# A change to a kernel

A Trainium2 kernel in raw Bass. Each change is traced through the code before it is run; then its result is given, and at the end why.

## The inputs

From the reference program:

~~~python
kernel_name = 'mk_seq_preln_d1_jaxref_r8_cb44a8'
~~~

The reference program's inputs, by name, type and shape:

~~~text
L0_attn_x: float32 [4, 1024, 128]
L0_attn_Wq: float32 [128, 128]
L0_attn_bq: float32 [128]
L0_attn_Wk: float32 [128, 128]
L0_attn_bk: float32 [128]
L0_attn_Wv: float32 [128, 128]
L0_attn_bv: float32 [128]
L0_attn_Wo: float32 [128, 128]
L0_attn_bo: float32 [128]
L0_attn_m: float32 [16]
L0_ffn_router_w: float32 [16, 128]
L0_ffn_gate_up_proj: float32 [16, 128, 256]
L0_ffn_down_proj: float32 [16, 128, 128]
L0_ffn_shared_gate_w: float32 [512, 128]
L0_ffn_shared_up_w: float32 [512, 128]
L0_ffn_shared_down_w: float32 [128, 512]
~~~

## The kernel

This version passes the check below. Parts that the changes do not touch are left out, as marked.

~~~python
from contextlib import ExitStack
import numpy as np
import concourse.bass as bass
from concourse import mybir
ALU = mybir.AluOpType
ACT = mybir.ActivationFunctionType
AX = mybir.AxisListType
F32 = mybir.dt.float32
F32R = mybir.dt.float32r
I32 = mybir.dt.int32
P = 128
def build_block(nc, x, Wq, bq, Wk, bk, Wv, bv, Wo, bo, m, router_w, gate_up, down, shared_gate, shared_up,
                shared_down, out):
    B, S, D = x.shape
    HEADS = m.shape[0]
    HD = D // HEADS
    E, _, F2 = gate_up.shape
    F = F2 // 2
    SF = shared_gate.shape[0]
    T = B * S
    NT = T // P
    TB = S // P
    Q = 4
    NQ = NT // Q
    QB = TB // Q
    KC = SF // P
    NG = -(-(NT + E - 1) // Q)
    SLOTS = NG * Q
    QKV = 3 * D
    W = D + 1
    QRING = 2
    RING = 3
    EPS = 1e-5
    C1 = 2
# ... lines 35 to 41 left out
    assert D == P and F == P and QB == 2 and NG == 12 and KC == 4 and E * REG < FAR
# ... lines 43 to 46 left out
    with ExitStack() as ctx:
        def sb(name, shape, dt=F32):
            return ctx.enter_context(nc.sbuf_tensor(name, shape, dt))
        def sem(name):
            return ctx.enter_context(nc.semaphore(name))
# ... lines 52 to 57 stand in the diff
        nm2 = sb("nm2", [P, NT])
        st2 = sb("st2", [P, NT, 6])
        mv2 = sb("mv2", [P, NT, 2])
        rs2 = sb("rs2", [P, NT])
        w_o = sb("w_o", [P, D])
        ident = sb("ident", [P, P])
        before = sb("before", [P, P])
# ... lines 65 to 71 left out
        rwT = sb("rwT", [P, E])
# ... lines 73 to 106 left out
        with ExitStack() as attention:
            def sb_a(name, shape, dt=F32):
                return attention.enter_context(nc.sbuf_tensor(name, shape, dt))
# ... lines 110 to 116 stand in the diff
            vkm = sb_a("vkm", [P, 2, D])
            wb = sb_a("wb", [P, 2, D])
            w_qkv = sb_a("w_qkv", [P, QKV])
            b_qkv = sb_a("b_qkv", [P, QKV])
            center = sb_a("center", [P, P])
            w_c = sb_a("w_c", [P, QKV])
            m_col = sb_a("m_col", [P, 1])
            m_tmp = sb_a("m_tmp", [P, 4])
            head_mask = sb_a("head_mask", [P, D])
            rw_in = sb_a("rw_in", [E, D])
# ... lines 127 to 135 left out
        xg = sb("xg", [P, SLOTS, W])
# ... lines 137 to 139 left out
        esc = sb("esc", [P, SLOTS])
        xgT = sb("xgT", [P, 2, Q * P])
        eg_act = sb("eg_act", [P, 2, Q, F])
        e_act = sb("e_act", [P, 2, Q, F])
# ... lines 144 to 146 left out
        bank = [ctx.enter_context(nc.psum_tensor(f"bank{i}", [P, 512], F32)) for i in range(4)]
        pair = ctx.enter_context(nc.psum_tensor("quad_banks", [P, 4, 512], F32))
        ps_xT, ps_qy, ps_vk, ps_log = bank
# ... lines 150 to 152 left out
        ld_x = [sem(f"ld_x{c}") for c in range(NQ)]
        ld_wg, ld_wd, ld_m = sem("ld_wg"), sem("ld_wd"), sem("ld_m")
        ld_b, ld_bo, ld_wo, ld_wa, ld_ws = sem("ld_b"), sem("ld_bo"), sem("ld_wo"), sem("ld_wa"), sem("ld_ws")
        k_col, k_id, k_pool, k_ids = sem("k_col"), sem("k_id"), sem("k_pool"), sem("k_ids")
        z_done, zero_st = sem("z_done"), sem("zero_st")
        dch = sem("dch")
        ach = sem("ach")
        m_step = sem("m_step")
        var1, std1, rstd1 = sem("var1"), sem("std1"), sem("rstd1")
        center_rdy, wc_mm, wc_rdy, bo_rdy = sem("center_rdy"), sem("wc_mm"), sem("wc_rdy"), sem("bo_rdy")
        xT_mm, xT_sb = sem("xT_mm"), sem("xT_sb")
        qkv_mm, qkv_sb, sq_done = sem("qkv_mm"), sem("qkv_sb"), sem("sq_done")
        ssum, floored, nrm, rn_rdy = sem("ssum"), sem("floored"), sem("nrm"), sem("rn_rdy")
        v_rdy, q_rdy = sem("v_rdy"), sem("q_rdy")
        vk_mm, vkm_rdy, wb_mm, wb_rdy = sem("vk_mm"), sem("vkm_rdy"), sem("wb_mm"), sem("wb_rdy")
        qT_mm, qT_sb, y_mm, x1_rdy = sem("qT_mm"), sem("qT_sb"), sem("y_mm"), sem("x1_rdy")
        var2, std2, rstd2, h_rdy = sem("var2"), sem("std2"), sem("rstd2"), sem("h_rdy")
        su_mm, su_cp, su_lo, log_mm = sem("su_mm"), sem("su_cp"), sem("su_lo"), sem("log_mm")
        hT_hi_rdy, hT_rdy = sem("hT_hi_rdy"), sem("hT_rdy")
        cnt_rdy, seen_rdy, base_mm, pos_rdy = sem("cnt_rdy"), sem("seen_rdy"), sem("base_mm"), sem("pos_rdy")
        tot_mm, cols_rdy, cols_mm, table_rdy = sem("tot_mm"), sem("cols_rdy"), sem("cols_mm"), sem("table_rdy")
        scat = [sem("scat0"), sem("scat1")]
# ... lines 175 to 181 stand in the diff
        y_st = [sem(f"y_st{i}") for i in range(YRING)]
        y_row_rdy = sem("y_row_rdy")
        back = [sem("back0"), sem("back1")]
        fin, out_st = sem("fin"), sem("out_st")
# ... lines 186 to 202 stand in the diff
        def slot_values(which, g, engine, top):
            _, vals = nc.values_load_multi_w_load_instructions(
                table_cols[0:1, which * SLOTS + g * Q:which * SLOTS + g * Q + Q], engines=(engine,), min_val=0,
# ... lines 206 to 208 left out
        def _(sp):
            for c in range(NQ):
                sp.dma_start(xres[:, Q * c:Q * c + Q, :], x_rows[:, Q * c:Q * c + Q, :]).then_inc(ld_x[c], 16)
# ... lines 212 to 226 left out
            def load(g):
# ... lines 228 to 232 left out
                for j in range(Q):
                    sp.dma_start(xg[:, g * Q + j, :], x_slots[bass.ds(first[j], P), :]).then_inc(xg_ld[g], 16)
# ... lines 235 to 249 left out
        def _(pool):
# ... lines 251 to 265 left out
            g.affine_select(out=head_mask[:], in_=head_mask[:], compare_op=ALU.is_ge, fill=0.0, base=0,
                            pattern=[[-HD, HEADS], [0, HD]], channel_multiplier=1).then_inc(k_pool, 1)
# ... lines 268 to 274 left out
            g.affine_select(out=head_mask[:], in_=head_mask[:], compare_op=ALU.is_ge, fill=0.0, base=HD - 1,
                            pattern=[[HD, HEADS], [0, HD]], channel_multiplier=-1).then_inc(k_pool, 1)
# ... lines 277 to 285 left out
            def scale_heads(c, col, r_col, done):
                pool.wait_ge(rn_rdy, c + 1)
                v = qkv[:, c % QRING, :, col:col + D].rearrange("p j (n d) -> p j n d", d=HD)
                r = rn[:, c % 2, :, r_col:r_col + HEADS].unsqueeze(3).broadcast_to([P, Q, HEADS, HD])
# ... lines 290 to 296 stand in the diff
                if c >= 1:
                    pool.wait_ge(seen_rdy, c)
                g.tensor_tensor(seen[:, c + 1], seen[:, c], incl[:, c % 2, :, Q - 1], ALU.add).then_inc(seen_rdy, 1)
            def scatter(c):
                pool.wait_ge(pos_rdy, c + 1)
                for t in tiles(c):
                    if t >= 2:
# ... lines 304 to 330 stand in the diff
            for t in range(NT):
                if t >= 2:
                    pool.wait_ge(back[t % 2], 16 * (t // 2))
                g.indirect_dma_start(out=h_rows[:, t, 0:D], out_offset=None, in_=y_slots,
# ... lines 335 to 337 left out
        def _(act):
            a = nc.scalar
            act.dma_start(m_col[:], m.unsqueeze(1).broadcast_to([HEADS, HD])).then_inc(ld_m, 16)
            for dst, src in ((w_qkv[:, 0:D], Wq), (w_qkv[:, D:2 * D], Wk), (w_qkv[:, 2 * D:QKV], Wv)):
                act.dma_start(dst, src).then_inc(ld_wa, 16)
            act.wait_ge(xT_mm, turn_no["x", 0])
            a.copy(xT[:, 0], ps_xT[:]).then_inc(xT_sb, 1)
            act.wait_ge(ld_m, 16)
            act.wait_ge(k_col, 1)
            a.activation(m_tmp[:, 0:1], m_col[:], ACT.Exp, bias=zero_col[:], scale=-1.0).then_inc(ach, 1)
            act.wait_ge(m_step, 1)
            a.activation(m_tmp[:, 3:4], m_tmp[:, 2:3], ACT.Exp, bias=zero_col[:],
                         scale=-float(np.log(S))).then_inc(ach, 1)
            def std(dst, mv, var, done, c):
# ... lines 352 to 359 stand in the diff
                last.then_inc(h_rdy, 1)
            def xT_copy(c):
                act.wait_ge(xT_mm, turn_no["x", c])
# ... lines 363 to 376 stand in the diff
                    act.wait_ge(ssum, c)
                a.activation(sq[:], qkv[:, c % QRING, :, 0:2 * D], ACT.Square).then_inc(sq_done, 1)
            def head_norms(c):
                act.wait_ge(ssum, c + 1)
                a.activation(ss[:, c % 2], ss[:, c % 2], ACT.Relu, bias=floor_neg[:], scale=1.0).then_inc(floored, 1)
                if c >= 2:
                    act.wait_ge(q_rdy, c - 1)
                act.wait_ge(floored, c + 1)
                a.activation(rn[:, c % 2], ss[:, c % 2], ACT.Sqrt, bias=floor_col[:], scale=1.0).then_inc(nrm, 1)
            def qT_copy(c):
                act.wait_ge(qT_mm, c + 1)
                if c >= RING:
                    act.wait_ge(y_mm, c - RING + 1)
                a.copy(qT[:, c % RING], ps_qy[:]).then_inc(qT_sb, 1)
            def wb_copy(b):
                act.wait_ge(wb_mm, b + 1)
                if b >= 2:
                    act.wait_ge(y_mm, QB * (b - 1))
                a.copy(wb[:, b % 2], ps_vk[:, D:2 * D]).then_inc(wb_rdy, 1)
            def weights_hi(n):
                act.wait_ge(su_mm, n + 1)
                dst = (sgT[:, 0], suT[:, 0], sdT[:], rwT[:])[n]
                a.copy(dst, setup_bank[:, 0:dst.shape[1]]).then_inc(su_cp, 1)
            def silu_shared(n):
                act.wait_ge(s_gu_mm, n + 1)
                a.activation(sg_act[:, n % 2], pair[:, 2 * (n % 2)], ACT.Silu).then_inc(s_silu, 1)
            act.wait_ge(wc_mm, 1)
# ... lines 404 to 433 stand in the diff
                act.wait_ge(table_rdy, 1)
                first = slot_values(0, 1, mybir.EngineType.Activation, E * REG - P)
                act.wait_ge(zero_st, 16)
                for landed in scat:
                    act.wait_ge(landed, 16 * NT // 2)
                for j in range(Q):
                    act.dma_start(xg[:, Q + j, :], x_slots[bass.ds(first[j], P), :]).then_inc(xg_ld[1], 16)
            def score(g):
                act.wait_ge(logit_rdy, g + 1)
                here = slice(g * Q, g * Q + Q)
                a.activation(logit_silu[:, here], logit[:, here], ACT.Silu).then_inc(logit_act, 1)
            def turned_rows(g):
# ... lines 446 to 448 left out
                a.copy(xgT[:, g % 2], ps_gT[:]).then_inc(gT_sb, 1)
            def gate(g):
# ... lines 451 to 457 stand in the diff
                    act.wait_ge(y_st[g % YRING], 16 * (g // YRING))
                a.copy(yg[:, g % YRING], ps_yg[:].rearrange("p (j d) -> p j d", d=D)).then_inc(yg_rdy, 1)
# ... lines 460 to 463 left out
            for g in range(NG + 2):
                if g < NG:
                    gate(g)
                if g + 2 < NG:
                    score(g + 2)
                if g + 1 < NG:
# ... lines 470 to 475 stand in the diff
                act.wait_ge(fin, c + 1)
                act.dma_start(out_rows[:, Q * c:Q * c + Q, :], xres[:, Q * c:Q * c + Q, :]).then_inc(out_st, 16)
        @block.vector
        def _(dve):
            v = nc.vector
            links = [0]
            def link(ins):
# ... lines 483 to 498 stand in the diff
                v.reciprocal(rs1[:, t], rs1[:, t]).then_inc(rstd1, 1)
            def h_scales(c):
                t = slice(Q * c, Q * c + Q)
                dve.wait_ge(std2, c + 1)
                link(v.reciprocal(rs2[:, t], rs2[:, t]))
                v.scalar_tensor_tensor(out=nm2[:, t], in0=mv2[:, t, 0], scalar=-1.0, in1=rs2[:, t], op0=ALU.mult,
                                       op1=ALU.mult).then_inc(rstd2, 1)
            def take_qkv(c):
                if c == 0:
                    dve.wait_ge(ld_b, 16 * 3)
                dve.wait_ge(rstd1, c + 1)
                if c >= QRING:
                    dve.wait_ge(qT_mm, c - QRING + 1)
                    dve.wait_ge(vk_mm, c - QRING + 1)
                for j, t in enumerate(tiles(c)):
                    if j % 2 == 0:
                        dve.wait_ge(qkv_mm, 2 * c + j // 2 + 1)
                    last = v.scalar_tensor_tensor(out=qkv[:, c % QRING, j, :], in0=pair[:, j, 0:QKV],
                                                  scalar=rs1[:, t:t + 1], in1=b_qkv[:], op0=ALU.mult, op1=ALU.add)
                    if j % 2:
                        last.then_inc(qkv_sb, 1)
            def head_sums(c):
                dve.wait_ge(sq_done, c + 1)
                if c >= 2:
                    dve.wait_ge(nrm, c - 1)
                v.tensor_reduce(ss[:, c % 2], sq[:].rearrange("p j (n d) -> p j n d", d=HD), AX.X, ALU.add
                                ).then_inc(ssum, 1)
            def inv_norms(c):
                dve.wait_ge(nrm, c + 1)
                v.reciprocal(rn[:, c % 2], rn[:, c % 2]).then_inc(rn_rdy, 1)
            def mask_vk(b):
                dve.wait_ge(vk_mm, QB * (b + 1))
# ... lines 531 to 549 stand in the diff
                top = h_rows[:, Q * c:Q * c + Q, D]
                link(v.tensor_reduce(top, logits, AX.X, ALU.max))
                link(v.tensor_tensor(far[:], logits, top.unsqueeze(2).broadcast_to([P, Q, E]), ALU.is_lt))
                link(v.scalar_tensor_tensor(out=far[:], in0=far[:], scalar=FAR, in1=place_of[:], op0=ALU.mult,
                                            op1=ALU.add))
                link(v.tensor_reduce(near[:], far[:], AX.X, ALU.min))
                link(v.tensor_tensor(hot[:, c].rearrange("p e t -> p t e"), far[:],
                                     near[:].unsqueeze(2).broadcast_to([P, Q, E]), ALU.is_equal))
                if c >= 2:
                    dve.wait_ge(seen_rdy, c - 1)
                v.tensor_tensor_scan(incl[:, c % 2].rearrange("p e t -> p (e t)"),
                                     run_mask[:].rearrange("p e t -> p (e t)"),
                                     hot[:, c].rearrange("p e t -> p (e t)"), 0.0, ALU.mult, ALU.add).then_inc(cnt_rdy, 1)
            def place(c):
                dve.wait_ge(base_mm, c + 1)
                base = log_bank(c)[:, 128:128 + E]
                link(v.tensor_tensor(offs[:], incl[:, c % 2], base.unsqueeze(2).broadcast_to([P, E, Q]), ALU.add))
                link(v.tensor_tensor(offs[:], offs[:], hot[:, c], ALU.mult))
                link(v.tensor_reduce(rank[:], offs[:].rearrange("p e t -> p t e"), AX.X, ALU.add))
                v.tensor_tensor(pos[:, Q * c:Q * c + Q], rank[:], near[:], ALU.add).then_inc(pos_rdy, 1)
            def slot_table():
# ... lines 571 to 598 left out
            def act_shared(n):
                dve.wait_ge(s_silu, n + 1)
                if n >= 2:
                    dve.wait_ge(s_dn_mm, n - 1)
                v.tensor_tensor(s_act[:, n % 2], pair[:, 2 * (n % 2) + 1], sg_act[:, n % 2], ALU.mult
                                ).then_inc(s_act_rdy, 1)
            def add_shared(c):
                dve.wait_ge(s_dn_mm, (c + 1) * KC)
                r = xres[:, Q * c:Q * c + Q, :]
                v.tensor_tensor(r, ps_y[c % 2][:].rearrange("p (j d) -> p j d", d=D), r, ALU.add).then_inc(y_free, 1)
            def add_experts(c):
# ... lines 610 to 613 left out
                v.tensor_tensor(r, r, h_rows[:, Q * c:Q * c + Q, 0:D], ALU.add).then_inc(fin, 1)
            v.memset(zeros[:], 0.0).then_inc(z_done, 1)
            dve.wait_ge(k_id, 1)
            v.tensor_scalar(center[:], ident[:], -1.0 / D, None, ALU.add).then_inc(center_rdy, 1)
            v.tensor_copy(ones_r[:], ones[0:2, :])
            x_stats(0)
            dve.wait_ge(ach, 1)
            link(v.tensor_scalar(m_tmp[:, 1:2], m_tmp[:, 0:1], 1.0, None, ALU.add))
            v.reciprocal(m_tmp[:, 2:3], m_tmp[:, 1:2]).then_inc(m_step, 1)
            x_stats(1)
# ... lines 624 to 626 left out
            link(v.tensor_copy(bo_top[:], bo_in[:]))
            link(v.tensor_scalar(bo_top[:].bitcast(F32), bo_top[:].bitcast(F32), two_col[:], None, ALU.mult))
# ... lines 629 to 687 stand in the diff
                    dve.wait_ge(e_dn_mm, g - 1)
                v.tensor_copy(e_actT[:, g % 2], ps_aT[:]).then_inc(aT_sb, 1)
            def score(g):
                dve.wait_ge(xg_ld[g], 16 * Q)
                here = slice(g * Q, g * Q + Q)
                link(v.tensor_tensor(logit_inv[:, here], xg[:, here, D], xg[:, here, D], ALU.mult))
                link(v.tensor_scalar(logit_inv[:, here], logit_inv[:, here], TINY, APART, ALU.is_lt, ALU.mult))
                v.tensor_tensor(logit[:, here], logit_inv[:, here], xg[:, here, D], ALU.add).then_inc(logit_rdy, 1)
                dve.wait_ge(logit_rdy, g + 1)
                link(v.reciprocal(logit_inv[:, here], logit[:, here]))
                dve.wait_ge(logit_act, g + 1)
                v.tensor_tensor(esc[:, here], logit_silu[:, here], logit_inv[:, here], ALU.mult).then_inc(esc_rdy, 1)
# ... lines 700 to 719 left out
        def _(pe):
            te = nc.tensor
            pe.wait_ge(k_id, 1)
            def center_weights():
                pe.wait_ge(center_rdy, 1)
                pe.wait_ge(ld_wa, 16 * 3)
                te.matmul(pair[:, 0, 0:QKV], center[:], w_qkv[:], start=True, stop=True).then_inc(wc_mm, 1)
            def turn(src, kind, c):
                n = turn_no[kind, c]
                if kind == "x":
                    pe.wait_ge(ld_x[c], 16)
                else:
                    pe.wait_ge(h_rdy, c + 1)
                if n > 1:
                    pe.wait_ge(xT_sb, n - 1)
                for j, t in enumerate(tiles(c)):
                    last = te.transpose(ps_xT[:, P * j:P * j + P], src[:, t, 0:D], ident[:])
                last.then_inc(xT_mm, 1)
            def project(c):
                if c == 0:
                    pe.wait_ge(wc_rdy, 1)
                pe.wait_ge(xT_sb, turn_no["x", c])
                for j in range(Q):
                    if j % 2 == 0 and c >= 1:
                        pe.wait_ge(qkv_sb, 2 * (c - 1) + j // 2 + 1)
                    last = te.matmul(pair[:, j, 0:QKV], xT[:, c % 2, P * j:P * j + P], w_c[:], start=True, stop=True)
                    if j % 2:
                        last.then_inc(qkv_mm, 1)
            def v_by_k(c):
                b, h = divmod(c, QB)
                if h == 0 and b >= 1:
                    pe.wait_ge(wb_rdy, b)
                pe.wait_ge(v_rdy, c + 1)
                for j in range(Q):
                    last = te.matmul(ps_vk[:, 0:D], qkv[:, c % QRING, j, 2 * D:QKV], qkv[:, c % QRING, j, D:2 * D],
                                     start=(h == 0 and j == 0), stop=(h == QB - 1 and j == Q - 1))
                last.then_inc(vk_mm, 1)
            def fold_wo(b):
                if b == 0:
                    pe.wait_ge(ld_wo, 16)
                pe.wait_ge(vkm_rdy, b + 1)
# ... lines 761 to 780 stand in the diff
                                     start=False, stop=(j == Q - 1))
                last.then_inc(y_mm, 1)
            def split_product(out, lhs, rhs):
                te.matmul(out, lhs[:, 0], rhs[:, 0], start=True, stop=False)
# ... lines 785 to 799 stand in the diff
                pe.wait_ge(cnt_rdy, c + 1)
                to = log_bank(c)[:, 128:128 + E]
                mine = incl[:, c % 2, :, Q - 1]
                if c == 0:
                    te.matmul(to, before[:], mine, start=True, stop=True).then_inc(base_mm, 1)
                else:
                    te.matmul(to, before[:], mine, start=True, stop=False)
                    pe.wait_ge(seen_rdy, c)
                    te.matmul(to, ones[:], seen[:, c], start=False, stop=True).then_inc(base_mm, 1)
            def count_all():
                pe.wait_ge(seen_rdy, NQ)
                pe.wait_ge(pos_rdy, NQ)
                te.matmul(ps_vk[:, 160:160 + E], ones[:], seen[:, NQ], start=True, stop=True).then_inc(tot_mm, 1)
            def turn_table():
                pe.wait_ge(cols_rdy, 1)
                te.matmul(ps_vk[0:1, 256:256 + SLOTS], slot_cols[:, 0:1], ident[:, 0:SLOTS], start=True, stop=True)
                te.matmul(ps_vk[0:1, 256 + SLOTS:256 + 2 * SLOTS], slot_cols[:, 1:2], ident[:, 0:SLOTS], start=True,
                          stop=True).then_inc(cols_mm, 1)
            def turn_weights(n):
                if n == 0:
                    pe.wait_ge(ld_ws, 16 * 4)
                else:
                    pe.wait_ge(su_cp, n)
                    pe.wait_ge(su_lo, min(n, 2))
                if n == 3:
                    last = te.transpose(setup_bank[:, 0:E], rw_in[:], ident[0:E, 0:E])
                else:
                    for k in range(KC):
                        src = (sg_in[:, k, :], su_in[:, k, :], sd_in[:, P * k:P * k + P])[n]
                        last = te.transpose(setup_bank[:, P * k:P * k + P], src, ident[:])
                last.then_inc(su_mm, 1)
            def gate_up_shared(n):
                c, k = divmod(n, KC)
                pe.wait_ge(hT_rdy, c + 1)
                if n >= 2:
                    pe.wait_ge(s_act_rdy, n - 1)
                h = hT[:, :, 512 * c:512 * c + 512]
                split_product(pair[:, 2 * (k % 2)], sgT[:, :, P * k:P * k + P], h)
                split_product(pair[:, 2 * (k % 2) + 1], suT[:, :, P * k:P * k + P], h).then_inc(s_gu_mm, 1)
            def down_shared(n):
                c, k = divmod(n, KC)
                pe.wait_ge(s_act_rdy, n + 1)
                if k == 0:
                    pe.wait_ge(y_free, max(c, 1))
                for j in range(Q):
                    here = slice(P * j, P * j + P)
                    last = te.matmul(ps_y[c % 2][:, here], s_act[:, n % 2, here], sdT[:, D * k:D * k + D],
                                     start=(k == 0 and j == 0), stop=(k == KC - 1 and j == Q - 1))
                last.then_inc(s_dn_mm, 1)
# ... lines 849 to 904 stand in the diff
                    mm = te.transpose(ps_gT[:, P * j:P * j + P], xg[:, g * Q + j, 0:D], ident[:])
                mm.then_inc(gT_mm, 1)
            def gate_up_experts(g):
                cols = slot_values(1, g, mybir.EngineType.PE, (E - 1) * D)
                pe.wait_ge(gT_sb, g + 1)
                if g >= 2:
                    pe.wait_ge(e_act_rdy, g - 1)
                for j in range(Q):
                    mm = te.matmul(gate_up_banks(g % 2)[:, j, :], xgT[:, g % 2, P * j:P * j + P],
                                   gu_cols[:, bass.ds(cols[j] * 2, F2)], start=True, stop=True)
                mm.then_inc(e_gu_mm, 1)
                return cols
            def turn_act(g):
                pe.wait_ge(e_act_rdy, g + 1)
# ... lines 919 to 923 left out
            def down_experts(g, cols):
# ... lines 925 to 927 left out
                for j in range(Q):
                    here = slice(P * j, P * j + P)
# ... lines 930 to 935 left out
            pe.wait_ge(s_act_rdy, C1 * KC)
# ... lines 937 to 966 left out
~~~

## The check

Each version is built for the chip and then run in the instruction-level simulator with its race detector on. The run must end, and the outputs must be finite and agree with the reference within bounds. A version can fail by a data race, a semaphore race, a deadlock, NaN or inf, wrong values, a read of memory that it has not written, or a refusal by the build. The simulator fills memory that was never written with NaN and refuses most reads of bytes that still belong to an earlier tile.

## Change 1, to the kernel above

~~~diff
--- before.py
+++ after.py
@@ -52,6 +52,7 @@
         xres = sb("xres", [P, NT, D])
         h_rows = sb("h_rows", [P, NT, W])
         hT = sb("hT", [P, 2, T], F32R)
+        hT_full = sb("hT_full", [P, T])
         st1 = sb("st1", [P, NT, 6])
         mv1 = sb("mv1", [P, NT, 2])
         rs1 = sb("rs1", [P, NT])
@@ -110,7 +111,6 @@
             qkv = sb_a("qkv", [P, QRING, Q, QKV])
             sq = sb_a("sq", [P, Q, 2 * D])
             xT = sb_a("xT", [P, 2, Q * P])
-            hT_raw = sb_a("hT_raw", [P, 2, Q * P])
             qT = sb_a("qT", [P, RING, Q * P])
             ss = sb_a("ss", [P, 2, Q, 2 * HEADS])
             rn = sb_a("rn", [P, 2, Q, 2 * HEADS])
@@ -175,7 +175,7 @@
         s_gu_mm, s_silu, s_act_rdy, s_dn_mm = sem("s_gu_mm"), sem("s_silu"), sem("s_act_rdy"), sem("s_dn_mm")
         y_free = sem("y_free")
         xg_ld = [sem(f"xg_ld{g}") for g in range(NG)]
-        logit_rdy, logit_act, esc_rdy, xg_rdy = sem("logit_rdy"), sem("logit_act"), sem("esc_rdy"), sem("xg_rdy")
+        logit_rdy, logit_act, esc_rdy = sem("logit_rdy"), sem("logit_act"), sem("esc_rdy")
         gT_mm, gT_sb, e_gu_mm, e_silu, e_act_rdy = (
             sem("gT_mm"), sem("gT_sb"), sem("e_gu_mm"), sem("e_silu"), sem("e_act_rdy"))
         aT_mm, aT_sb, e_dn_mm, yg_rdy = sem("aT_mm"), sem("aT_sb"), sem("e_dn_mm"), sem("yg_rdy")
@@ -186,17 +186,15 @@
         block = ctx.enter_context(nc.Block())
         def tiles(c):
             return range(Q * c, Q * c + Q)
-        STEPS = NQ + 3
-        def live(c):
-            return 0 <= c < NQ
-        def attended(s):
-            return [c for c in range(NQ) if min(c + 3, NQ + 1) == s]
-        def turned(s):
-            return [c for c in range(NQ) if min(c + 4, NQ + 2) == s]
+        attended = [[], [], [], [0], [1], [2], [3], [4, 5]]
+        routed = [[], [], [], [], [0], [1], [2], [3]]
         turns = [("x", 0), ("x", 1)]
-        for s in range(1, STEPS):
-            turns += [("h", c) for c in turned(s)] + [("x", s + 1)] * live(s + 1)
+        for s in range(1, NQ):
+            turns += [("h", c) for c in routed[s]] + [("x", s + 1)] * (s + 1 < NQ)
+        turns += [("h", c) for c in range(4, NQ)]
         turn_no = {turn: n + 1 for n, turn in enumerate(turns)}
+        q_before = {c: s for s in range(NQ) for c in attended[s]} | {6: NQ, 7: NQ}
+        y_before = [sum(len(attended[s]) for s in range(c + 1)) for c in range(NQ)]
         table_cols = table[:].rearrange("o a n -> o (a n)")
         def gate_up_banks(par):
             return pair[:, 2 * par:2 * par + 2, :].rearrange("p a (b n) -> p (a b) n", b=2)
@@ -290,7 +288,7 @@
                 g.tensor_tensor(v, v, r, ALU.mult).then_inc(done, 1)
             def hT_lo(c):
                 pool.wait_ge(hT_hi_rdy, c + 1)
-                g.tensor_tensor(hT[:, 1, 512 * c:512 * c + 512], hT_raw[:, c % 2],
+                g.tensor_tensor(hT[:, 1, 512 * c:512 * c + 512], hT_full[:, 512 * c:512 * c + 512],
                                 hT[:, 0, 512 * c:512 * c + 512].bitcast(F32), ALU.subtract).then_inc(hT_rdy, 1)
             def count(c):
                 pool.wait_ge(cnt_rdy, c + 1)
@@ -304,27 +302,24 @@
                         pool.wait_ge(scat[t % 2], 16 * (t // 2))
                     g.indirect_dma_start(out=x_slots, out_offset=bass.IndirectOffsetOnAxis(ap=pos[:, t:t + 1], axis=0),
                                          in_=h_rows[:, t, :], in_offset=None).then_inc(scat[t % 2], 16)
-            for s in range(STEPS):
-                if live(s - 1):
-                    scale_heads(s - 1, 2 * D, HEADS, v_rdy)
-                    scale_heads(s - 1, 0, 0, q_rdy)
-                for c in turned(s):
-                    hT_lo(c)
-                if live(s - 5):
-                    count(s - 5)
-                if live(s - 6):
-                    scatter(s - 6)
-            scatter(STEPS - 6)
-            for c in range(STEPS - 5, NQ):
-                count(c)
-                scatter(c)
-            def score_rows(g_no):
-                pool.wait_ge(esc_rdy, g_no + 1)
-                here = slice(g_no * Q, g_no * Q + Q)
-                g.tensor_tensor(xg[:, here, 0:D], xg[:, here, 0:D],
-                                esc[:, here].unsqueeze(2).broadcast_to([P, Q, D]), ALU.mult).then_inc(xg_rdy, 1)
-            for g_no in range(NG):
-                score_rows(g_no)
+            for s in range(NQ):
+                scale_heads(s, 2 * D, HEADS, v_rdy)
+                scale_heads(s, 0, 0, q_rdy)
+                for c in routed[s]:
+                    count(c)
+                    scatter(c)
+            count(4)
+            scatter(4)
+            hT_lo(0)
+            count(5)
+            scatter(5)
+            count(6)
+            scatter(6)
+            count(7)
+            scatter(7)
+            hT_lo(1)
+            for c in range(2, NQ):
+                hT_lo(c)
             for stored in y_st:
                 pool.wait_ge(stored, 16 * NG // YRING)
             pool.wait_ge(y_row_rdy, 1)
@@ -352,8 +347,12 @@
                 t = slice(Q * c, Q * c + Q)
                 act.wait_ge(var, c + 1)
                 a.activation(dst[:, t], mv[:, t, 1], ACT.Sqrt, bias=eps_col[:], scale=1.0).then_inc(done, 1)
+            def x1_copy(c):
+                act.wait_ge(y_mm, c + 1)
+                a.copy(xres[:, Q * c:Q * c + Q, :], ps_qy[:].rearrange("p (j d) -> p j d", d=D)).then_inc(x1_rdy, 1)
             def norm_h(c):
                 act.wait_ge(rstd2, c + 1)
+                act.wait_ge(x1_rdy, c + 1)
                 for t in tiles(c):
                     last = a.activation(h_rows[:, t, 0:D], xres[:, t, :], ACT.Identity, bias=nm2[:, t:t + 1],
                                         scale=rs2[:, t:t + 1])
@@ -363,14 +362,12 @@
                 if c >= 2:
                     act.wait_ge(qkv_mm, 2 * (c - 1))
                 a.copy(xT[:, c % 2], ps_xT[:]).then_inc(xT_sb, 1)
+            def hT_raw(c):
+                act.wait_ge(xT_mm, turn_no["h", c])
+                a.copy(hT_full[:, 512 * c:512 * c + 512], ps_xT[:]).then_inc(xT_sb, 1)
             def hT_hi(c):
-                act.wait_ge(xT_mm, turn_no["h", c])
-                if c >= 2:
-                    act.wait_ge(hT_rdy, c - 1)
-                    act.wait_ge(log_mm, c - 1)
-                a.copy(hT_raw[:, c % 2], ps_xT[:]).then_inc(xT_sb, 1)
                 act.wait_ge(xT_sb, turn_no["h", c])
-                a.copy(hT[:, 0, 512 * c:512 * c + 512], hT_raw[:, c % 2]).then_inc(hT_hi_rdy, 1)
+                a.copy(hT[:, 0, 512 * c:512 * c + 512], hT_full[:, 512 * c:512 * c + 512]).then_inc(hT_hi_rdy, 1)
             def square(c):
                 act.wait_ge(qkv_sb, 2 * (c + 1))
                 if c >= 1:
@@ -404,30 +401,39 @@
             a.copy(w_c[:], pair[:, 0, 0:QKV]).then_inc(wc_rdy, 1)
             std(rs1, mv1, var1, std1, 0)
             xT_copy(1)
-            for s in range(STEPS):
-                if live(s + 1):
+            for s in range(NQ):
+                if s + 1 < NQ:
                     std(rs1, mv1, var1, std1, s + 1)
-                for c in turned(s):
-                    hT_hi(c)
+                for c in routed[s]:
+                    hT_raw(c)
+                if s >= 1:
+                    qT_copy(s - 1)
                 if 1 <= s < 5:
                     weights_hi(s - 1)
-                if live(s):
-                    square(s)
-                if live(s - 1):
-                    qT_copy(s - 1)
-                if attended(s):
-                    std(rs2, mv2, var2, std2, attended(s)[0])
-                if s >= 1 and live(s + 1):
+                square(s)
+                if s >= 1 and s + 1 < NQ:
                     xT_copy(s + 1)
-                if live(s):
-                    head_norms(s)
-                if attended(s):
-                    norm_h(attended(s)[0])
-                if s == NQ + 1:
-                    std(rs2, mv2, var2, std2, NQ - 1)
-                    norm_h(NQ - 1)
-                if live(s - 1) and (s - 1) % 2:
-                    wb_copy((s - 1) // 2)
+                head_norms(s)
+                if s >= 2 and s % 2 == 0:
+                    wb_copy(s // 2 - 1)
+                for c in attended[s]:
+                    x1_copy(c)
+                    std(rs2, mv2, var2, std2, c)
+                    norm_h(c)
+                if s in (6, 7):
+                    hT_hi(s - 6)
+            hT_raw(4)
+            qT_copy(7)
+            wb_copy(3)
+            x1_copy(6)
+            std(rs2, mv2, var2, std2, 6)
+            hT_raw(5)
+            norm_h(6)
+            x1_copy(7)
+            std(rs2, mv2, var2, std2, 7)
+            hT_raw(6)
+            norm_h(7)
+            hT_raw(7)
             for n in range(C1 * KC):
                 silu_shared(n)
             def load_second():
@@ -451,7 +457,11 @@
                 act.wait_ge(e_gu_mm, g + 1)
                 if g >= 2:
                     act.wait_ge(e_act_rdy, g - 1)
-                a.activation(eg_act[:, g % 2], gate_up_banks(g % 2)[:, :, 0:F], ACT.Silu).then_inc(e_silu, 1)
+                act.wait_ge(esc_rdy, g + 1)
+                for j in range(Q):
+                    last = a.activation(eg_act[:, g % 2, j], gate_up_banks(g % 2)[:, j, 0:F], ACT.Silu,
+                                        scale=esc[:, g * Q + j:g * Q + j + 1])
+                last.then_inc(e_silu, 1)
             def take_y(g):
                 act.wait_ge(e_dn_mm, g + 1)
                 if g >= YRING:
@@ -470,6 +480,8 @@
                     turned_rows(g + 1)
                 if g >= 2:
                     take_y(g - 2)
+                if 1 <= g < 1 + NQ - C1:
+                    hT_hi(C1 + g - 1)
             for n in range(C1 * KC, NQ * KC):
                 silu_shared(n)
             for c in range(1, NQ, 2):
@@ -483,16 +495,16 @@
                 links[0] += 1
                 ins.then_inc(dch, 1)
                 dve.wait_ge(dch, links[0])
-            def stats(c, st, mv, done):
-                for t in tiles(c):
-                    last = v.bn_stats(st[:, t, :], xres[:, t, :])
+            def stats(c, st, mv, done, rows):
+                for j, t in enumerate(tiles(c)):
+                    last = v.bn_stats(st[:, t, :], rows[:, j, :])
                 link(last)
                 for t in tiles(c):
                     last = v.bn_aggr(mv[:, t, :], st[:, t, :])
                 last.then_inc(done, 1)
             def x_stats(c):
                 dve.wait_ge(ld_x[c], 16)
-                stats(c, st1, mv1, var1)
+                stats(c, st1, mv1, var1, xres[:, Q * c:Q * c + Q, :])
             def x_scales(c):
                 t = slice(Q * c, Q * c + Q)
                 dve.wait_ge(std1, c + 1)
@@ -531,19 +543,16 @@
                 if b >= 2:
                     dve.wait_ge(wb_mm, b - 1)
                 v.tensor_tensor(vkm[:, b % 2], ps_vk[:, 0:D], head_mask[:], ALU.mult).then_inc(vkm_rdy, 1)
-            def add_attn(c):
+            def x1_stats(c):
                 dve.wait_ge(y_mm, c + 1)
-                r = xres[:, Q * c:Q * c + Q, :]
-                v.tensor_tensor(r, ps_qy[:].rearrange("p (j d) -> p j d", d=D), r, ALU.add).then_inc(x1_rdy, 1)
-                dve.wait_ge(x1_rdy, c + 1)
-                stats(c, st2, mv2, var2)
+                stats(c, st2, mv2, var2, ps_qy[:].rearrange("p (j d) -> p j d", d=D))
             def weights_lo(n):
                 dve.wait_ge(su_cp, n + 1)
                 w = (sgT, suT)[n]
                 v.tensor_tensor(w[:, 1], setup_bank[:, 0:w.shape[2]], w[:, 0].bitcast(F32), ALU.subtract
                                 ).then_inc(su_lo, 1)
             def log_bank(c):
-                return ps_vk if c == NQ - 1 else ps_log
+                return ps_vk if c in (5, 7) else ps_log
             def choose(c):
                 dve.wait_ge(log_mm, c + 1)
                 logits = log_bank(c)[:, 0:Q * E].rearrange("p (t e) -> p t e", e=E)
@@ -629,59 +638,65 @@
             v.tensor_tensor(bo_two[:], bo_in[:].unsqueeze(1).broadcast_to([2, Q, D]),
                             bo_top[:].bitcast(F32).unsqueeze(1).broadcast_to([2, Q, D]), ALU.subtract
                             ).then_inc(bo_rdy, 1)
-            for s in range(STEPS):
-                if live(s):
-                    take_qkv(s)
+            for s in range(NQ):
+                take_qkv(s)
                 if s == 0:
                     dve.wait_ge(ach, 2)
                     dve.wait_ge(k_pool, 3)
                     link(v.tensor_scalar(head_mask[:], head_mask[:], m_tmp[:, 3:4], None, ALU.mult))
-                if attended(s):
-                    add_attn(attended(s)[0])
-                if live(s - 1) and (s - 1) % 2:
-                    mask_vk((s - 1) // 2)
-                if live(s - 5):
-                    choose(s - 5)
+                if s >= 2 and s % 2 == 0:
+                    mask_vk(s // 2 - 1)
+                if s + 2 < NQ:
+                    x_stats(s + 2)
                 if 1 <= s < 3:
                     weights_lo(s - 1)
-                if live(s):
-                    head_sums(s)
-                if live(s + 1):
+                if s + 1 < NQ:
                     x_scales(s + 1)
-                if attended(s):
-                    h_scales(attended(s)[0])
-                if s == NQ + 1:
-                    add_attn(NQ - 1)
-                    h_scales(NQ - 1)
-                if live(s - 5):
-                    place(s - 5)
-                if live(s + 2):
-                    x_stats(s + 2)
-                if live(s):
-                    inv_norms(s)
+                head_sums(s)
+                for c in routed[s]:
+                    choose(c)
+                inv_norms(s)
+                if attended[s]:
+                    x1_stats(attended[s][0])
+                for c in routed[s]:
+                    place(c)
+                for c in attended[s]:
+                    h_scales(c)
+                    if c == 4:
+                        x1_stats(5)
+            mask_vk(3)
+            choose(4)
+            place(4)
+            x1_stats(6)
+            h_scales(6)
+            choose(5)
+            x1_stats(7)
+            h_scales(7)
             v.engine_nop().then_inc(y_free, 1)
+            place(5)
+            choose(6)
+            place(6)
+            choose(7)
+            place(7)
+            act_shared(0)
+            act_shared(1)
+            slot_table()
             def shared_step(n, lo, hi):
                 if n < hi * KC:
                     act_shared(n)
                 if n >= (lo + 1) * KC and n % KC == 2:
                     add_shared(n // KC - 1)
-            for n in range(C1 * KC + 1):
-                if n == 0:
-                    choose(NQ - 2)
-                if n == 1:
-                    place(NQ - 2)
-                    choose(NQ - 1)
-                if n == 2:
-                    place(NQ - 1)
-                if n == 3:
-                    slot_table()
+            for n in range(2, C1 * KC):
                 shared_step(n, 0, C1)
             def gated(g):
                 dve.wait_ge(e_silu, g + 1)
                 if g >= 2:
                     dve.wait_ge(aT_mm, g - 1)
-                v.tensor_tensor(e_act[:, g % 2], gate_up_banks(g % 2)[:, :, F:F2], eg_act[:, g % 2], ALU.mult
-                                ).then_inc(e_act_rdy, 1)
+                for j in range(Q):
+                    last = v.scalar_tensor_tensor(out=e_act[:, g % 2, j], in0=gate_up_banks(g % 2)[:, j, F:F2],
+                                                  scalar=esc[:, g * Q + j:g * Q + j + 1], in1=eg_act[:, g % 2, j],
+                                                  op0=ALU.mult, op1=ALU.mult)
+                last.then_inc(e_act_rdy, 1)
             def turned_act(g):
                 dve.wait_ge(aT_mm, g + 1)
                 if g >= 2:
@@ -761,20 +776,24 @@
                 te.matmul(ps_vk[:, D:2 * D], vkm[:, b % 2], w_o[:], start=True, stop=True).then_inc(wb_mm, 1)
             def turn_q(c):
                 pe.wait_ge(q_rdy, c + 1)
-                if c >= 2:
-                    pe.wait_ge(x1_rdy, c - 1)
+                if y_before[c] > 0:
+                    pe.wait_ge(x1_rdy, y_before[c])
+                    pe.wait_ge(var2, y_before[c])
                 if c >= 1:
                     pe.wait_ge(qT_sb, c)
                 for j in range(Q):
                     last = te.transpose(ps_qy[:, P * j:P * j + P], qkv[:, c % QRING, j, 0:D], ident[:])
                 last.then_inc(qT_mm, 1)
             def attend(c):
-                pe.wait_ge(qT_sb, min(c + 2, NQ))
+                pe.wait_ge(qT_sb, q_before[c])
                 if c == 0:
                     pe.wait_ge(bo_rdy, 1)
                 else:
                     pe.wait_ge(x1_rdy, c)
+                    pe.wait_ge(var2, c)
                 te.matmul(ps_qy[:], ones_r[:], bo_two[:].rearrange("p j d -> p (j d)"), start=True, stop=False)
+                te.matmul(ps_qy[:], ident[:], xres[:, Q * c:Q * c + Q, :].rearrange("p j d -> p (j d)"), start=False,
+                          stop=False)
                 pe.wait_ge(wb_rdy, c // QB + 1)
                 for j in range(Q):
                     last = te.matmul(ps_qy[:, P * j:P * j + P], qT[:, c % RING, P * j:P * j + P], wb[:, c // QB % 2],
@@ -785,15 +804,20 @@
                 te.matmul(out, lhs[:, 0], rhs[:, 1], start=False, stop=False)
                 return te.matmul(out, lhs[:, 1], rhs[:, 0], start=False, stop=True)
             def log_bank(c):
-                return ps_vk if c == NQ - 1 else ps_log
+                return ps_vk if c in (5, 7) else ps_log
             def route(c):
                 pe.wait_ge(xT_sb, turn_no["h", c])
-                if c == NQ - 1:
+                if c == 0:
+                    pe.wait_ge(su_cp, 4)
+                elif c == 5:
                     pe.wait_ge(wb_rdy, NQ // QB)
-                elif c >= 1:
+                    pe.wait_ge(pos_rdy, c - 1)
+                elif c >= 6:
+                    pe.wait_ge(pos_rdy, c - 1)
+                else:
                     pe.wait_ge(pos_rdy, c)
                 for j in range(Q):
-                    last = te.matmul(log_bank(c)[:, E * j:E * j + E], hT_raw[:, c % 2, P * j:P * j + P], rwT[:],
+                    last = te.matmul(log_bank(c)[:, E * j:E * j + E], hT_full[:, P * (Q * c + j):P * (Q * c + j + 1)], rwT[:],
                                      start=True, stop=True)
                 last.then_inc(log_mm, 1)
             def count_before(c):
@@ -849,56 +873,62 @@
             turn(xres, "x", 0)
             turn(xres, "x", 1)
             center_weights()
-            for s in range(STEPS):
-                if live(s):
-                    project(s)
-                for c in attended(s):
-                    attend(c)
-                    if c == NQ - 2:
-                        turn(h_rows, "h", c - 1)
-                if s == NQ + 1:
-                    pe.wait_ge(qkv_sb, 2 * NQ)
-                    gate_up_shared(0)
-                else:
-                    for c in turned(s):
-                        turn(h_rows, "h", c)
-                if live(s - 1):
+            for s in range(NQ):
+                project(s)
+                for c in routed[s]:
+                    turn(h_rows, "h", c)
+                if s >= 1:
                     v_by_k(s - 1)
+                for c in routed[s]:
+                    route(c)
+                if s >= 1:
                     turn_q(s - 1)
-                if s >= 1 and live(s + 1):
+                if s >= 1 and s + 1 < NQ:
                     turn(xres, "x", s + 1)
                 if s < 4:
                     turn_weights(s)
-                if s == NQ:
-                    fold_wo(NQ // QB - 1)
-                if live(s - 5):
-                    count_before(s - 5)
-                for c in turned(s):
-                    if c == 0:
-                        pe.wait_ge(su_cp, 4)
-                    if s == NQ + 2 and c == NQ - 2:
-                        gate_up_shared(1)
-                    route(c)
-                if live(s) and s >= 1 and (s - 1) % 2:
-                    fold_wo((s - 1) // 2)
-            count_before(NQ - 2)
-            for n in range(C1 * KC):
-                if n >= 2:
-                    gate_up_shared(n)
-                if n == 2:
-                    count_before(NQ - 1)
-                if n == 3:
-                    count_all()
-                if n == 4:
-                    turn_table()
-                if n >= 2:
-                    down_shared(n - 2)
+                if s >= 2 and s % 2 == 0:
+                    fold_wo(s // 2 - 1)
+                if attended[s]:
+                    attend(attended[s][0])
+                for c in routed[s]:
+                    count_before(c)
+                if len(attended[s]) > 1:
+                    attend(attended[s][1])
+            turn(h_rows, "h", 4)
+            v_by_k(7)
+            turn_q(7)
+            route(4)
+            fold_wo(3)
+            turn(h_rows, "h", 5)
+            attend(6)
+            count_before(4)
+            gate_up_shared(0)
+            route(5)
+            attend(7)
+            gate_up_shared(1)
+            count_before(5)
+            turn(h_rows, "h", 6)
+            route(6)
+            turn(h_rows, "h", 7)
+            count_before(6)
+            route(7)
+            count_before(7)
+            gate_up_shared(2)
+            down_shared(0)
+            count_all()
+            gate_up_shared(3)
+            down_shared(1)
+            turn_table()
+            for n in range(4, C1 * KC):
+                gate_up_shared(n)
+                down_shared(n - 2)
             down_shared(C1 * KC - 2)
             down_shared(C1 * KC - 1)
             gu_cols = w_gu[:].rearrange("p e c -> p (e c)")
             dn_cols = w_dn[:].rearrange("p e c -> p (e c)")
             def rows_of(g):
-                pe.wait_ge(xg_rdy, g + 1)
+                pe.wait_ge(xg_ld[g], 16 * Q)
                 if g >= 1:
                     pe.wait_ge(gT_sb, g)
                 for j in range(Q):
~~~

### Trace

1. Hunks in order.
- SBUF: `hT_full` [P, T] is added outside the attention stack. `hT_raw` (4 KiB per partition) goes.
- `xg_rdy` goes.
- `attended` and `routed` become tables. `turns`, `q_before` and `y_before` follow from them.
- Pool: `hT_lo` reads `hT_full`, the step order changes, and `score_rows` is removed.
- ACT: `x1_copy` (`ps_qy` to `xres`) is new, `hT_hi` splits into `hT_raw` and `hT_hi`, and the step loop is reordered. `gate` takes `scale=esc`, and late `hT_hi` calls move into the expert loop.
- DVE: `stats` takes rows, and `x1_stats` reads `ps_qy`. `log_bank` gives `ps_vk` for 5 and 7, the schedule is new, and `gated` multiplies by `esc`.
- PE: `turn_q` and `attend` wait on `var2`, and an `ident` by `xres` matmul is added. `route` has new waits, the schedule is new, and `rows_of` waits on `xg_ld`.

2. Space. `hT_full` adds T*4 = 16 KiB and attention loses 4 KiB. Several allocations are left out, so no total can be formed.

3. Turn numbers. The list gives x0, x1, x2, x3, x4, h0, x5, h1, x6, h2, x7, h3, h4..h7. PE at s=4 issues `turn(h_rows, "h", 0)` and later `turn(xres, "x", 5)`. ACT at s=4 issues `hT_raw(0)` and later `xT_copy(5)`. Both orders agree with `turn_no`: h0 is 6 and x5 is 7.

4. `ps_qy` sharing. `y_before[3]` = 1, and `turn_q(3)` runs at s=4 after `attend(0)` at s=3. It waits for x1_rdy 1 and var2 1, so both readers have finished. `y_before[7]` = 6, which matches attends 0..5. `q_before[0]` = 3 and `turn_q(2)` is the last turn before `attend(0)`, so the bank is evacuated. Writes against reads are closed.

5. Do ACT and DVE read `ps_qy` together? `x1_copy(c)` and `x1_stats(c)` both wait only for `y_mm, c + 1`. Nothing separates the two reads of one bank. The Trainium skill's PSUM page lists ScalarE-read with VectorE-read on one bank and quadrant as a collision on the chip. Whether the check's race detector counts two reads is not shown, so this stays open as possible, first met at s=3.

6. New matmul operand. `ident` is [P, P] F32 and `xres[:, Q*c:Q*c+Q, :]` is 512 columns F32, giving one bank with start=False after the `ones_r` matmul opened the group. `ident.T @ xres` adds the residual that `add_attn` used to add. `xres` chunk c has landed, since `turn("x", c)` on PE waited for `ld_x[c]`. ACT overwrites `xres` only after y_mm c+1, and DVE's `x_stats(c)` read is behind var1, on which `std` waited. Legal and ordered.

7. The step loops, all engines, early trips.
- s=1: PE runs `project(1)`, `v_by_k(0)`, `turn_q(0)`, `turn x2`, `turn_weights(1)`. ACT runs `std(2)`, `qT_copy(0)` (qT_mm 1), `weights_hi(0)` (su_mm 1, issued by PE at s=0). `routed[1]` is empty, so nothing on PE stands ahead of `turn_q(0)` that needs this step's `weights_hi`.
- s=2: `fold_wo(0)` needs vkm_rdy 1. DVE's `mask_vk(0)` needs vk_mm 2, from `v_by_k(1)` earlier in PE's same step. ACT then runs `wb_copy(0)`. It moves.
- s=3: PE issues `turn_q(2)`, `turn x4`, `turn_weights(3)`, then `attend(0)` with qT_sb 3 and wb_rdy 1. ACT issues `qT_copy(2)`, `weights_hi(2)`, `square(3)`, and later `x1_copy(0)`, `norm_h(0)`. `turn_weights(3)` waits for su_cp 3, which `weights_hi(2)` gives. It moves, and su_cp ends the step at 3.

8. s=4, the first trip with `routed[4] = [0]`. PE order: `project(4)`, `turn(h_rows, "h", 0)`, `v_by_k(3)`, `route(0)`, `turn_q(3)`. `route(0)` waits for xT_sb 6 and then, by `if c == 0: pe.wait_ge(su_cp, 4)`, for the fourth weight copy. ACT order: `std(..., 5)`, `hT_raw(0)`, `qT_copy(3)`, `weights_hi(3)`.

9. Can su_cp reach 4 first? Its increment is in `a.copy(dst, setup_bank...).then_inc(su_cp, 1)`, once per `weights_hi(n)`. The calls are n = s - 1 under `1 <= s < 5`, so n=3 comes at s=4, behind `qT_copy(3)`. `qT_copy(3)` opens with `act.wait_ge(qT_mm, c + 1)`, that is 4. The printed increment of qT_mm is `last.then_inc(qT_mm, 1)` in `turn_q`. Calls 0, 1 and 2 have run at s=1, 2 and 3, giving 3. Call 3 stands on PE after `route(0)`. So PE waits for su_cp 4 with 3 present, and ACT waits for qT_mm 4 with 3 present. Neither queue passes a blocked wait.

10. Could the removed order have hidden this? Before, ACT ran `weights_hi(s - 1)` ahead of `qT_copy(s - 1)`, and PE ran `turn_q` ahead of `route`. Both orders are reversed in the diff, which closes the cycle. Pool and DVE do not increment either semaphore in printed code, and the left-out PE lines 937 to 966 come after the schedule.

11. Do earlier waits hold up to there? `hT_raw(0)` needs xT_mm 6: PE's `turn h0` waits for h_rdy 1 from `norm_h(0)` at s=3 and xT_sb 5 from `xT_copy(4)` at s=3. `v_by_k(3)` needs v_rdy 4 from Pool at s=3. Both engines therefore reach the cycle.

12. Remaining places, briefly. `route(5)` on `ps_vk` waits for wb_rdy 4, which covers `mask_vk(3)` and `wb_copy(3)`. `route(6)` waits for pos_rdy 5, so `place(4)` has left `ps_log`. `route(7)` waits for pos_rdy 6, so `place(5)` has left `ps_vk`. `gated` reads `esc` behind e_silu, and ACT waited for esc_rdy g+1. silu(esc·g)·esc·u equals the old scaling of both halves. `hT_hi(2..7)` falls at g = 1..6. None of these fails.

13. Weighing. The PE/ACT cycle at s=4 does not depend on timing: su_cp stays at 3 and qT_mm at 3. The paired reads of `ps_qy` in step 5 come earlier but are only possible as a reported fault, because neither read changes data. The forecast is a hang.

Verdict before the run: it deadlocks (chance of passing: 2 in 100).

### Result

The version failed with a data race.

~~~text
PsumBankConflict: PSUM bank conflict (core 0): DVE READ(bank1) and the earlier Activation READ(bank1) both use PSUM bank 1, partitions 0-31, and nothing orders them: the earlier instruction is Activation instruction #37 and engine DVE is only synchronized with Activation instructions through #36.
Prior Instruction I-873 : ACT TensorCopy wait:S[y_mm]>=1 out=[dt.float32@xres_set:[[4096, 128], [1, 512]]] in=[dt.float32@bank1_set:[[512, 128], [1, 512]]]  update:S[x1_rdy]++1
Current Instruction I-1482 : DVE BNStats wait:S[y_mm]>=1 out=[dt.float32@st2_set:[[192, 128], [1, 6]]] in=[dt.float32@bank1_set:[[512, 128], [1, 128]]] 
~~~

## Trying a fix

Step 5 found it: on bank 1, `x1_copy`'s TensorCopy (Activation #37) and `x1_stats`'s BNStats both wait only for `y_mm`; DVE knows Activation through #36. An `x1_rdy` wait separates them. Steps 8 and 9 show the hidden su_cp/qT_mm cycle, mended by ACT order.

~~~diff
--- before.py
+++ after.py
@@ -407,8 +407,8 @@
                 for c in routed[s]:
                     hT_raw(c)
+                if 1 <= s < 5:
+                    weights_hi(s - 1)
                 if s >= 1:
                     qT_copy(s - 1)
-                if 1 <= s < 5:
-                    weights_hi(s - 1)
                 square(s)
                 if s >= 1 and s + 1 < NQ:
@@ -545,4 +545,5 @@
                 v.tensor_tensor(vkm[:, b % 2], ps_vk[:, 0:D], head_mask[:], ALU.mult).then_inc(vkm_rdy, 1)
             def x1_stats(c):
+                dve.wait_ge(x1_rdy, c + 1)
                 dve.wait_ge(y_mm, c + 1)
                 stats(c, st2, mv2, var2, ps_qy[:].rearrange("p (j d) -> p j d", d=D))
~~~

`x1_rdy` at c + 1 puts the whole ACT copy before the DVE read; the `var2` waits on PE still cover the later writes. ACT reaches `x1_copy(c)` without needing that chunk's `var2`, so the wait adds no cycle. `weights_hi(3)` needs only su_mm 4 from s=3, so `route(0)` gets su_cp 4 before `turn_q(3)`. Space is unchanged. The remaining risk is a later fault in the new schedule or in left-out lines. Chance of passing: 82 in 100.

The patched version passed the check.

The run confirms that the two edits together pass; neither was tested alone, and the patched version was not run on a chip. The wait orders the ACT copy before the DVE statistics and so cures the fault. It gives up the overlap of those two reads. The ACT swap takes back one reordered line pair. `x1_stats` still reads `ps_qy`, so the `var2` waits on PE remain needed, while its own `y_mm` wait is now redundant.

## Why change 1 failed

The deciding rule is that two engines may not use one PSUM bank and quadrant unordered, even for two reads; the Trainium skill's PSUM page states it. Before the change only DVE's `add_attn` read the finished sum.

A chip would be harmed if the reads overlap. That page measured ScalarE-read against VectorE-read as raising `PSUM_COLLISION`, with mostly wrong data for the colliding readers. This kernel on a chip: not run.

The trace in hindsight. Step 5 found the exact pair, the bank and the trip s=3, but left it open. Step 13 then made the wrong call, "only possible as a reported fault, because neither read changes data". That assumed a read pair is harmless, although step 5 had already cited the page that counts it as a collision. The pair is unordered on every schedule, and `attend(0)` at s=3 precedes the cycle at s=4. The race therefore had to rank first.

The PE/ACT cycle of steps 8 to 11 recounts correctly. The reported run stopped on the race, so the hang was never run. The patched version does not have the cycle: it places `weights_hi(s - 1)` ahead of `qT_copy(s - 1)`, so su_cp can reach 4 and release `route(0)`.

To carry over. When a change gives a second engine its own read of a PSUM bank and quadrant that another engine reads, check that the two reads are ordered against each other, because waits for the same producer do not order them. Where two faults are found, rank them by the trip on which each is first met.
